# A change to a kernel

A Trainium2 kernel in raw Bass. Each change is traced through the code before it is run; then its result is given, and at the end why.

## The inputs

From the reference program:

~~~python
kernel_name = 'mk_dlrm_tower_d1_rec_r8_39e909'
~~~

The reference program's inputs, by name, type and shape:

~~~text
r_gnn_feature: float32 [1024, 128]
ids: int32 [1024, 33]
tbl_0: float32 [125000, 128]
tbl_1: float32 [1250, 128]
tbl_2: float32 [1000, 128]
tbl_3: float32 [1250, 128]
tbl_4: float32 [12500, 128]
tbl_5: float32 [1250, 128]
tbl_6: float32 [12500, 128]
tbl_7: float32 [12500, 128]
tbl_8: float32 [1250, 128]
tbl_9: float32 [1250, 128]
tbl_10: float32 [1250, 128]
tbl_11: float32 [12500, 128]
tbl_12: float32 [12500, 128]
tbl_13: float32 [12500, 128]
tbl_14: float32 [1250, 128]
tbl_15: float32 [12500, 128]
tbl_16: float32 [12500, 128]
tbl_17: float32 [1000, 128]
tbl_18: float32 [1250, 128]
tbl_19: float32 [1250, 128]
tbl_20: float32 [1250, 128]
tbl_21: float32 [1000, 128]
tbl_22: float32 [1000, 128]
tbl_23: float32 [1000, 128]
tbl_24: float32 [1250, 128]
tbl_25: float32 [1250, 128]
tbl_26: float32 [1000, 128]
tbl_27: float32 [1000, 128]
tbl_28: float32 [1250, 128]
tbl_29: float32 [1000, 128]
tbl_30: float32 [1250, 128]
tbl_31: float32 [1000, 128]
tbl_32: float32 [1000, 128]
W_top1: float32 [384, 512]
b_top1: float32 [512]
W_top2: float32 [512, 256]
b_top2: float32 [256]
W_top3: float32 [256, 1]
L0_rec_attn_W: float32 [128, 128]
L0_rec_attn_b: float32 [128]
~~~

## The kernel

This version passes the check below.

~~~python
import concourse.bass as bass
from concourse import mybir
from contextlib import ExitStack
FP32 = mybir.dt.float32
FP32R = mybir.dt.float32r
BF16 = mybir.dt.bfloat16
I32 = mybir.dt.int32
ALU = mybir.AluOpType
ACT = mybir.ActivationFunctionType
AX = mybir.AxisListType
class Tile:
    def __init__(self, loop, ahead):
        self.loop, self.ahead = loop, ahead
    def __add__(self, n):
        return Tile(self.loop, self.ahead + n)
    def __sub__(self, n):
        return Tile(self.loop, self.ahead - n)
    def times(self, each, more=0):
        if isinstance(self.loop, int):
            return (self.loop + self.ahead) * each + more
        return self.loop * each + (self.ahead * each + more)
    def odd(self):
        return (self.loop + self.ahead) % 2
    def below(self, n):
        return isinstance(self.loop, int) and self.loop + self.ahead < n
def afm_tower(nc, gnn, ids, tables, w1, b1, w2, b2, w3, attn_w, attn_b, out):
    P = 128
    B, D = gnn.shape
    F = len(tables)
    T = B // P
    K = (F - 1) // 2
    FX = F + K
    PAIRS = K * F
    HALF = PAIRS // 2
    GROUPS = 4
    STEPS = P // GROUPS
    H1, H2 = w1.shape[1], w2.shape[1]
    K1, M1, K2, M2 = w1.shape[0] // P, H1 // P, H2 and H1 // P, H2 // P
    NATIVE = 1
    SPLIT = GROUPS - NATIVE
    FB = 4
    FU = 2 * FB
    FUNITS = -(-F // FU)
    I = F - 1
    AUNITS = I // FU
    QS = P // I
    Q = range(QS)
    YB = 512 // I
    YS = 2 * YB
    YR = P // YS
    FIELD_BUFS = 2
    jobs = {s: [] for s in range(STEPS)}
    for c in range(AUNITS):
        jobs[(4, 5, 8, 9)[c]].append(("attn_t", c))
    for c in range(FUNITS):
        jobs[STEPS - 4 - FUNITS + c].append(("x_t", c))
    for n in range(YR):
        jobs[11 + 2 * n].append(("fields", n))
    for n in range(3):
        jobs[(18, 20, 21)[n]].append(("mlp", n))
    COUNT = {"attn_t": AUNITS, "fields": YR, "mlp": 3, "x_t": FUNITS}
    ATTN_STEPS = {2: (0, (0, 1)), 3: (0, (2, 3)), 6: (1, (0, 1)), 7: (1, (2, 3))}
    RING = 3
    units = []
    for s in range(STEPS):
        if s == STEPS - 1:
            units += [None] * (-(len(units) + GROUPS) % RING)
        units += [("sample", s * GROUPS + j) for j in range(GROUPS)] + jobs[s]
    place = {u: n for n, u in enumerate(units) if u}
    ctx = ExitStack()
    with ctx:
        def sb(name, shape, dt=FP32):
            return ctx.enter_context(nc.sbuf_tensor(name, shape, dt))
        def pb(name, shape):
            return ctx.enter_context(nc.psum_tensor(name, shape, FP32))
        def sem(name):
            return ctx.enter_context(nc.semaphore(name))
        ids_all = sb("ids_all", [P, T, F], I32)
        ids_now = sb("ids_now", [P, F], I32)
        ids_seen = sb("ids_seen", [P, 1], I32)
        x_rows = sb("x_rows", [P, F, D])
        xt = sb("xt", [D, 2, P, FX])
        inner = sb("inner", [D, 2, GROUPS * PAIRS])
        inner_hi = sb("inner_hi", [D, 2, SPLIT * PAIRS], FP32R)
        inner_lo = sb("inner_lo", [D, 2, SPLIT * PAIRS], FP32R)
        fm = sb("fm", [P, 2, GROUPS * PAIRS])
        gnn_blocks = sb("gnn_blocks", [P, GROUPS, STEPS, STEPS])
        x_fields = sb("x_fields", [P, FIELD_BUFS, YS // QS, D])
        exp_pairs = sb("exp_pairs", [P, F * FX])
        exp_folded = sb("exp_folded", [P, K, I])
        attn_rows = sb("attn_rows", [P, I // 2, QS, I])
        attn_t = sb("attn_t", [P, I, P])
        weighted = sb("weighted", [D, YS, I])
        w1_sb = sb("w1_sb", [P, K1 - 1, H1])
        w2_sb = sb("w2_sb", [P, K2, H2])
        w3_sb = sb("w3_sb", [P, M2])
        b1_sb = sb("b1_sb", [P, M1])
        b2_sb = sb("b2_sb", [P, M2])
        attn_wt = sb("attn_wt", [D, P])
        attn_wt_hi = sb("attn_wt_hi", [D, P], FP32R)
        attn_wt_lo = sb("attn_wt_lo", [D, P], FP32R)
        attn_b_sb = sb("attn_b_sb", [P, 1])
        gnn_t = sb("gnn_t", [P, B])
        pooled = sb("pooled", [D, P])
        pooled100 = sb("pooled100", [D, P])
        h1 = sb("h1", [P, M1, P])
        h2 = sb("h2", [P, M2, P])
        y_row = sb("y_row", [1, P])
        ident = sb("ident", [P, P])
        zeros = sb("zeros", [P, HALF], BF16)
        quarter = sb("quarter", [P, QS])
        neg_max = sb("neg_max", [P, 1])
        exp_sum = sb("exp_sum", [P, 1])
        inv_sum = sb("inv_sum", [P, 1])
        inv_quarter = sb("inv_quarter", [P, QS])
        gnn_rows = x_fields[:, 0, 0:T, :]
        attn_w_rows = x_fields[:, 1, 0, :]
        ring = [pb(f"ring{i}", [P, 2, 512]) for i in range(RING)]
        scores = pb("scores", [P, 2, 512])
        def banks(unit):
            return ring[place[unit] % RING]
        scores_v = scores[:, :, 0:HALF]
        table_rows = nc.dram_tensor("x_dram", (B, F, D), FP32, kind="Internal").ap()
        s_ids = sem("ids_loaded")
        s_ids_now = sem("ids_now_copied")
        s_gather = [sem(f"rows_gathered{c}") for c in range(FUNITS)]
        s_store = sem("rows_stored")
        s_fields = [sem(f"fields_loaded{i}") for i in range(FIELD_BUFS)]
        s_small = sem("small_inputs_loaded")
        s_weights = sem("mlp_weights_loaded")
        s_const = sem("constants_made")
        s_zero = sem("dve_zeros_made")
        s_setup_t = sem("setup_transposed")
        s_setup = sem("setup_copied")
        s_blocks = sem("gnn_blocks_written")
        s_inner = sem("split_inner_ready")
        s_native = sem("native_inner_ready")
        s_hi = sem("inner_hi_ready")
        s_lo = sem("inner_lo_ready")
        s_hidden = sem("hidden_ready")
        s_fm = sem("fm_ready")
        s_red = sem("step_reduced")
        s_max = sem("max_ready")
        s_exp = sem("exp_ready")
        s_inv = sem("softmax_chain")
        s_attn = sem("attn_rows_ready")
        s_filled = {k: sem(f"{k}_filled") for k in ("attn_t", "fields", "mlp", "x_t")}
        s_emptied = {k: sem(f"{k}_emptied") for k in ("attn_t", "fields", "mlp", "x_t")}
        s_weighted = sem("weighted_ready")
        s_pooled = sem("pooled_summed")
        s_pooled100 = sem("pooled_scaled")
        s_out = sem("out_stored")
        def rows_here(eng, t, units):
            for c in units:
                n = 16 * min(FU, F - FU * c)
                eng.wait_ge(s_gather[c], t.times(n, n))
        def taken_out(t, unit):
            kind, n = unit
            if kind == "sample":
                return s_fm, t.times(P, n + 1)
            if kind == "fields":
                return s_weighted, t.times(YR, n + 1)
            return s_emptied[kind], t.times(COUNT[kind], n + 1)
        block = ctx.enter_context(nc.Block())
        def step(t, s):
            return (t, s) if s < STEPS else (t + 1, s - STEPS)
        def tiles(eng, body):
            body(Tile(0, 0), False, True)
            with eng.Fori(0, T - 2) as loop:
                body(Tile(loop, 1), True, True)
            body(Tile(0, T - 1), True, False)
        @block.sync
        def _(sp):
            sp.dma_start(ids_all[:], ids.rearrange("(t p) f -> p t f", p=P)).then_inc(s_ids, 16)
            sp.dma_start(attn_w_rows, attn_w).then_inc(s_small, 16)
            sp.dma_start(gnn_rows, gnn.rearrange("(t p) a -> p t a", p=P)).then_inc(s_small, 16)
            sp.dma_start(attn_b_sb[:], attn_b.rearrange("(a n) -> a n", n=1), allow_slow_non_contiguous=True).then_inc(s_small, 16)
            sp.dma_start(w1_sb[:], w1[0:2 * P, :].rearrange("(k p) n -> p k n", p=P)).then_inc(s_weights, 16)
            sp.dma_start(h1[:].rearrange("p m b -> p (m b)"), w1[2 * P:3 * P, :]).then_inc(s_weights, 16)
            sp.dma_start(w2_sb[:], w2.rearrange("(k p) n -> p k n", p=P)).then_inc(s_weights, 16)
            sp.dma_start(w3_sb[:], w3.rearrange("(k p) n -> p (k n)", p=P), allow_slow_non_contiguous=True).then_inc(s_weights, 16)
            sp.dma_start(b1_sb[:], b1.rearrange("(m p) -> p m", p=P), allow_slow_non_contiguous=True).then_inc(s_weights, 16)
            sp.dma_start(b2_sb[:], b2.rearrange("(m p) -> p m", p=P), allow_slow_non_contiguous=True).then_inc(s_weights, 16)
            def store_rows(t):
                sp.wait_ge(s_filled["x_t"], t.times(FUNITS, FUNITS))
                sp.dma_start(table_rows[bass.ds(t.times(P), P), :, :], x_rows[:]).then_inc(s_store, 16)
            def load_fields(t, r):
                rows = table_rows[bass.ds(t.times(P, r * YS), YS), :, :].rearrange("(s q) f d -> q f s d", q=QS)
                for q in Q:
                    sp.dma_start(x_fields[q * I:(q + 1) * I, r % FIELD_BUFS], rows[q, 1:F])\
                        .then_inc(s_fields[r % FIELD_BUFS], 16)
            def after(t, store):
                for r in range(YR):
                    if r == 0:
                        sp.wait_ge(s_store, t.times(16, 16))
                    if r < FIELD_BUFS and not t.below(1):
                        last = [n for n in range(YR) if n % FIELD_BUFS == r][-1]
                        sp.wait_ge(s_filled["fields"], t.times(YR, last + 1 - YR))
                    if r >= FIELD_BUFS:
                        sp.wait_ge(s_filled["fields"], t.times(YR, r - FIELD_BUFS + 1))
                    load_fields(t, r)
                if store:
                    store_rows(t + 2)
            store_rows(Tile(0, 0))
            store_rows(Tile(0, 1))
            sp.wait_ge(s_setup, 3)
            after(Tile(0, 0), True)
            with sp.Fori(0, T - 3) as loop:
                after(Tile(loop, 1), True)
            after(Tile(0, T - 2), False)
            after(Tile(0, T - 1), False)
            sp.wait_ge(s_store, 16 * T)
            sp.wait_ge(s_out, 16 * T)
        @block.gpsimd
        def _(pool):
            def gather(t, first=False):
                if not first:
                    pool.wait_ge(s_ids_now, t.times(2))
                    rows_here(pool, t - 1, range(FUNITS))
                    pool.wait_ge(s_filled["x_t"], t.times(FUNITS))
                    pool.wait_ge(s_store, t.times(16))
                nc.gpsimd.tensor_copy(ids_now[:], ids_all[:, bass.ds(t.times(1), 1), :].rearrange("p t f -> p (t f)"))\
                    .then_inc(s_ids_now, 1)
                pool.wait_ge(s_ids_now, t.times(2, 1))
                nc.gpsimd.tensor_tensor(ids_seen[:], ids_now[:, 0:1], ids_now[:, 1:2], ALU.add).then_inc(s_ids_now, 1)
                for f in range(F):
                    nc.gpsimd.indirect_dma_start(
                        out=x_rows[:, f, :], out_offset=None, in_=tables[f],
                        in_offset=bass.IndirectOffsetOnAxis(ap=ids_now[:, f:f + 1], axis=0),
                    ).then_inc(s_gather[f // FU], 16)
            nc.gpsimd.memset(ident[:], 1.0).then_inc(s_const, 1)
            pool.wait_ge(s_const, 1)
            nc.gpsimd.affine_select(out=ident[:], in_=ident[:], compare_op=ALU.is_equal, fill=0.0, base=0,
                                    pattern=[[-1, P]], channel_multiplier=1).then_inc(s_const, 1)
            pool.wait_ge(s_const, 2)
            pool.wait_ge(s_ids, 16)
            gather(Tile(0, 0), first=True)
            with pool.Fori(0, T - 1) as loop:
                gather(Tile(loop, 1))
        @block.scalar
        def _(act):
            def relus(t, s, j):
                act.wait_ge(s_hidden, t.times(P, s * GROUPS + j + 1))
                if j == 0 and not (s < 2 and t.below(1)):
                    act.wait_ge(s_red, t.times(STEPS, s - 1))
                dst = fm[:, s % 2, j * PAIRS:(j + 1) * PAIRS].rearrange("p (h n) -> p h n", h=2)
                nc.scalar.activation(dst, banks(("sample", s * GROUPS + j))[:, :, 0:HALF], ACT.Relu,
                                     bias=attn_b_sb[:, 0:1]).then_inc(s_fm, 1)
            def round_inner(t, s):
                act.wait_ge(s_inner, t.times(STEPS, s + 1))
                if not (t.below(1) and s < 2):
                    act.wait_ge(s_hidden, t.times(P, (s - 1) * GROUPS))
                nc.scalar.copy(inner_hi[:, s % 2, :], inner[:, s % 2, NATIVE * PAIRS:]).then_inc(s_hi, 1)
            def exps(t):
                act.wait_ge(s_max, t.times(1, 1))
                first = exp_pairs[:, 1:2]
                dst = bass.AP(tensor=first.tensor, offset=first.offset,
                              ap=[first.ap[0], [K // 2, 2], [1, K // 2], [FX + 1, F]])
                nc.scalar.activation(dst, scores_v.rearrange("b h (k i) -> b h k i", i=F), ACT.Exp,
                                     bias=neg_max[:, 0:1], accum_out=exp_sum[:, 0:1]).then_inc(s_exp, 1)
            def attn(t, half, samples):
                if half == 0:
                    act.wait_ge(s_inv, t.times(4, 4))
                    src = exp_folded[:]
                else:
                    act.wait_ge(s_filled["attn_t"], t.times(AUNITS, AUNITS // 2))
                    src = exp_pairs[:].rearrange("b (i c) -> b i c", c=FX)[:, K:I, 1:F]
                for q in samples:
                    last = nc.scalar.activation(attn_rows[:, :, q, :], src, ACT.Copy, scale=inv_quarter[:, q:q + 1])
                last.then_inc(s_attn, 1)
            def evacuate(t, job):
                kind, c = job
                src = banks(job)
                act.wait_ge(s_filled[kind], t.times(COUNT[kind], c + 1))
                if kind in ("attn_t", "x_t"):
                    n = min(FU, (F if kind == "x_t" else I) - FU * c)
                    h = -(-n // FB)
                    src = src[:, 0:h, 0:min(n, FB) * P].rearrange("p h (f b) -> p (h f) b", b=P)
                if kind == "attn_t":
                    last = nc.scalar.copy(attn_t[:, FU * c:FU * c + n, :], src)
                if kind == "x_t":
                    for at in (0, F)[:1 + (FU * c < K)]:
                        dst = xt[:, bass.ds(t.odd(), 1), :, at + FU * c:at + FU * c + n]\
                            .rearrange("d o b f -> d f (o b)")
                        last = nc.scalar.copy(dst, src)
                if kind == "mlp" and c < 2:
                    m, b, h = ((M1, b1_sb, h1), (M2, b2_sb, h2))[c]
                    for i in range(m):
                        last = nc.scalar.activation(h[:, i, :], src[:, 0, i * P:(i + 1) * P],
                                                    ACT.Relu, bias=b[:, i:i + 1])
                if kind == "mlp" and c == 2:
                    if not t.below(1):
                        act.wait_ge(s_out, t.times(16))
                    last = nc.scalar.copy(y_row[:], src[0:1, 0, 0:P])
                last.then_inc(s_emptied[kind], 1)
                if kind == "mlp" and c == 2:
                    act.wait_ge(s_emptied[kind], t.times(3, 3))
                    act.dma_start(out[bass.ds(t.times(P), P), :].rearrange("b n -> n b"), y_row[:]).then_inc(s_out, 16)
            def tile(t, before, behind):
                for s in range(STEPS):
                    relus(t, s, 0)
                    if before and s == 1:
                        exps(t - 1)
                    for j in range(1, GROUPS):
                        relus(t, s, j)
                    if s < STEPS - 2 or behind:
                        round_inner(*step(t, s + 2))
                    if before and s in ATTN_STEPS:
                        attn(t - 1, *ATTN_STEPS[s])
                    for job in jobs[s]:
                        if job[0] == "x_t" and behind:
                            evacuate(t + 1, job)
                        if job[0] in ("attn_t", "mlp") and before:
                            evacuate(t - 1, job)
            act.wait_ge(s_small, 48)
            act.wait_ge(s_weights, 96)
            act.wait_ge(s_setup, 3)
            nc.scalar.copy(attn_wt_hi[:], attn_wt[:]).then_inc(s_setup, 1)
            for c in range(FUNITS):
                evacuate(Tile(0, 0), ("x_t", c))
            for s in range(2):
                round_inner(Tile(0, 0), s)
            tiles(act, tile)
            exps(Tile(0, T - 1))
            for s in range(STEPS):
                if s in ATTN_STEPS:
                    attn(Tile(0, T - 1), *ATTN_STEPS[s])
                for job in jobs[s]:
                    if job[0] in ("attn_t", "mlp"):
                        evacuate(Tile(0, T - 1), job)
        @block.vector
        def _(dve):
            def product(t, s, first, n):
                x = xt[:, bass.ds(t.odd(), 1), first * STEPS + s:(first + n - 1) * STEPS + s + 1:STEPS, :]\
                    .rearrange("d o g f -> d (o g) f")
                lo = x[:, :, 0:F]
                part, sample, field = lo.ap
                lo = bass.AP(tensor=lo.tensor, offset=lo.offset, ap=[part, sample, [0, K], field])
                hi = x[:, :, 1:1 + F]
                hi = bass.AP(tensor=hi.tensor, offset=hi.offset, ap=[part, sample, [1, K], field])
                dst = inner[:, s % 2, first * PAIRS:(first + n) * PAIRS]
                return nc.vector.tensor_tensor(dst.rearrange("d (g k f) -> d g k f", g=n, k=K), lo, hi, ALU.mult)
            def split_product(t, s):
                if not (t.below(1) and s < 2):
                    dve.wait_ge(s_lo, t.times(STEPS, s - 1))
                product(t, s, NATIVE, SPLIT).then_inc(s_inner, 1)
            def native_product(t, s):
                if not (t.below(1) and s < 2):
                    dve.wait_ge(s_hidden, t.times(P, (s - 2) * GROUPS + NATIVE))
                product(t, s, 0, NATIVE).then_inc(s_native, 1)
            def rest_of_inner(t, s):
                dve.wait_ge(s_hi, t.times(STEPS, s + 1))
                nc.vector.tensor_tensor(inner_lo[:, s % 2, :], inner[:, s % 2, NATIVE * PAIRS:],
                                        inner_hi[:, s % 2, :].bitcast(FP32), ALU.subtract).then_inc(s_lo, 1)
            def gnn_block(t):
                b = gnn_blocks[:].rearrange("a g s c -> a g (s c)")
                dst = b[:, :, 0:(STEPS - 1) * (STEPS + 1) + 1:STEPS + 1]
                src = gnn_t[:, bass.ds(t.times(P), P)].rearrange("a (g s) -> a g s", g=GROUPS)
                nc.vector.tensor_scalar(dst, src, 1.0, None, ALU.mult).then_inc(s_blocks, 1)
            def row_max(t):
                dve.wait_ge(s_red, (t + 1).times(STEPS))
                nc.vector.tensor_reduce(neg_max[:, 0:1], scores_v, AX.XY, ALU.max, negate=True)\
                    .then_inc(s_max, 1)
            def fold(t):
                dve.wait_ge(s_exp, t.times(1, 1))
                nc.vector.reciprocal(inv_sum[:, 0:1], exp_sum[:, 0:1]).then_inc(s_inv, 1)
                pairs = exp_pairs[:].rearrange("b (i c) -> b i c", c=FX)
                nc.vector.tensor_copy(exp_folded[:], pairs[:, 0:K, 1:F]).then_inc(s_inv, 1)
                dve.wait_ge(s_inv, t.times(4, 2))
                nc.vector.tensor_scalar(inv_quarter[:], quarter[:], inv_sum[:, 0:1], None, ALU.mult)\
                    .then_inc(s_inv, 1)
                far = exp_folded[:, :, K:I]
                nc.vector.tensor_tensor(far, far, pairs[:, K + 1:F, F:FX].rearrange("b j i -> b i j"), ALU.add)\
                    .then_inc(s_inv, 1)
            def weigh(t, r):
                dve.wait_ge(s_filled["fields"], t.times(YR, r + 1))
                x = xt[:, bass.ds(t.odd(), 1), YS * r:YS * r + YS, 0:I].rearrange("d o (h b) f -> d (o h) b f", h=2)
                y = banks(("fields", r))[:].rearrange("d h (b f) -> d h b f", f=I)
                w = weighted[:].rearrange("d (h b) f -> d h b f", h=2)
                nc.vector.tensor_tensor(w, y, x, ALU.mult).then_inc(s_weighted, 1)
                dve.wait_ge(s_weighted, t.times(YR, r + 1))
                nc.vector.tensor_reduce(pooled[:, YS * r:YS * r + YS], weighted[:], AX.X, ALU.add)\
                    .then_inc(s_pooled, 1)
                dve.wait_ge(s_pooled, t.times(YR, r + 1))
                if r == YR - 1:
                    nc.vector.tensor_scalar(pooled100[:], pooled[:], 100.0, None, ALU.mult)\
                        .then_inc(s_pooled100, 1)
            def tile(t, before, behind):
                for s in range(STEPS):
                    if s == STEPS - 2 and behind:
                        dve.wait_ge(s_emptied["x_t"], (t + 2).times(FUNITS))
                    if s < STEPS - 2 or behind:
                        split_product(*step(t, s + 2))
                    if s < STEPS - 1 or behind:
                        rest_of_inner(*step(t, s + 1))
                    if s < STEPS - 2 or behind:
                        native_product(*step(t, s + 2))
                    if before and s == 0:
                        row_max(t - 1)
                        gnn_block(t)
                    if before and s == 1:
                        fold(t - 1)
                    for job in jobs[s]:
                        if job[0] == "fields" and before:
                            weigh(t - 1, job[1])
            nc.vector.memset(gnn_blocks[:], 0.0).then_inc(s_zero, 1)
            nc.vector.memset(exp_pairs[:], 0.0).then_inc(s_zero, 1)
            nc.vector.memset(zeros[:], 0.0).then_inc(s_zero, 1)
            dve.wait_ge(s_const, 2)
            nc.vector.tensor_reduce(quarter[:], ident[:].rearrange("p (n q) -> p q n", q=QS), AX.X, ALU.add)\
                .then_inc(s_zero, 1)
            dve.wait_ge(s_setup_t, 1)
            nc.vector.tensor_copy(gnn_t[:].rearrange("a (h b) -> a h b", h=2), ring[0][:]).then_inc(s_setup, 1)
            dve.wait_ge(s_setup_t, 2)
            nc.vector.tensor_copy(attn_wt[:], ring[1][:, 0, 0:P]).then_inc(s_setup, 2)
            dve.wait_ge(s_setup, 4)
            nc.vector.tensor_tensor(attn_wt_lo[:], attn_wt[:], attn_wt_hi[:].bitcast(FP32), ALU.subtract)\
                .then_inc(s_setup, 1)
            dve.wait_ge(s_zero, 4)
            dve.wait_ge(s_weights, 96)
            nc.vector.tensor_tensor(w1_sb[:, 0, :], w1_sb[:, 0, :], h1[:].rearrange("p m b -> p (m b)"), ALU.add).then_inc(s_setup, 1)
            gnn_block(Tile(0, 0))
            dve.wait_ge(s_emptied["x_t"], FUNITS)
            split_product(Tile(0, 0), 0)
            native_product(Tile(0, 0), 0)
            rest_of_inner(Tile(0, 0), 0)
            split_product(Tile(0, 0), 1)
            native_product(Tile(0, 0), 1)
            tiles(dve, tile)
            row_max(Tile(0, T - 1))
            fold(Tile(0, T - 1))
            for s in range(STEPS):
                for job in jobs[s]:
                    if job[0] == "fields":
                        weigh(Tile(0, T - 1), job[1])
        @block.tensor
        def _(pe):
            def claim(t, unit, before, behind):
                n = place[unit] - RING
                while n >= 0:
                    old = units[n]
                    there = old and (old[0] == "sample" or (behind if old[0] == "x_t" else before))
                    if there:
                        of = t if old[0] == "sample" else t + 1 if old[0] == "x_t" else t - 1
                        pe.wait_ge(*taken_out(of, old))
                        return
                    n -= RING
                if not t.below(1):
                    assert units[n][0] == "sample"
                    pe.wait_ge(*taken_out(t - 1, units[n]))
            def hidden_of(t, s, before, behind):
                pe.wait_ge(s_native, t.times(STEPS, s + 1))
                for j in range(GROUPS):
                    unit = ("sample", s * GROUPS + j)
                    claim(t, unit, before, behind)
                    if j == NATIVE:
                        pe.wait_ge(s_lo, t.times(STEPS, s + 1))
                    for h in range(2):
                        dst = banks(unit)[:, h, 0:HALF]
                        if j < NATIVE:
                            at = j * PAIRS + h * HALF
                            last = nc.tensor.matmul(dst, attn_wt[:], inner[:, s % 2, at:at + HALF],
                                                    start=True, stop=True)
                            continue
                        at = (j - NATIVE) * PAIRS + h * HALF
                        hi, lo = inner_hi[:, s % 2, at:at + HALF], inner_lo[:, s % 2, at:at + HALF]
                        nc.tensor.matmul(dst, attn_wt_lo[:], hi, start=True, stop=False)
                        nc.tensor.matmul(dst, attn_wt_hi[:], lo, start=False, stop=False)
                        last = nc.tensor.matmul(dst, attn_wt_hi[:], hi, start=False, stop=True)
                    last.then_inc(s_hidden, 1)
            def open_scores(t):
                if not t.below(1):
                    pe.wait_ge(s_exp, t.times(1))
                for h in range(2):
                    nc.tensor.matmul(scores[:, h, 0:HALF], zeros[:, 0:P], zeros[:], start=True, stop=False,
                                     skip_group_check=True)
            def reduce_step(t, s):
                if s == 0:
                    open_scores(t)
                    pe.wait_ge(s_blocks, t.times(1, 1))
                pe.wait_ge(s_fm, t.times(P, (s + 1) * GROUPS))
                for h in range(2):
                    for j in range(GROUPS):
                        at = j * PAIRS + h * HALF
                        last = nc.tensor.matmul(scores[32 * j:32 * j + 32, h, 0:HALF], gnn_blocks[:, j, s, :],
                                                fm[:, s % 2, at:at + HALF], start=False, stop=s == STEPS - 1,
                                                skip_group_check=True)
                last.then_inc(s_red, 1)
            def transpose_x(t, c):
                rows_here(pe, t, [c])
                for n in range(min(FU, F - FU * c)):
                    last = nc.tensor.transpose(banks(("x_t", c))[:, n // FB, n % FB * P:(n % FB + 1) * P],
                                               x_rows[:, FU * c + n, :], ident[:])
                last.then_inc(s_filled["x_t"], 1)
            def work(t, job):
                kind, c = job
                bank = banks(job)
                if kind == "attn_t":
                    pe.wait_ge(s_attn, t.times(len(ATTN_STEPS), 2 * (1 + c // (AUNITS // 2))))
                    for n in range(FU):
                        row = attn_rows[:, (FU * c + n) % (I // 2), :, :].rearrange("b q j -> b (q j)")
                        last = nc.tensor.transpose(bank[:, n // FB, n % FB * P:(n % FB + 1) * P], row, ident[:])
                if kind == "fields":
                    if c == 0:
                        pe.wait_ge(s_emptied["attn_t"], t.times(AUNITS, AUNITS))
                    buf, loads = c % FIELD_BUFS, len(range(c % FIELD_BUFS, YR, FIELD_BUFS))
                    pe.wait_ge(s_fields[buf], t.times(loads * 16 * QS, (c // FIELD_BUFS + 1) * 16 * QS))
                    for n in range(YS // QS):
                        at = c * YS + n * QS
                        rhs = attn_t[:, :, at:at + QS].rearrange("p i b -> p b i")
                        h, to = divmod(n * QS * I, 512)
                        last = nc.tensor.matmul(bank[:, h, to:to + QS * I], x_fields[:, buf, n, :], rhs,
                                                start=True, stop=True)
                if kind == "mlp":
                    g = gnn_t[:, bass.ds(t.times(P), P)]
                    w, ins, m_of = ((w1_sb, (g, pooled100[:]), M1),
                                    (w2_sb, [h1[:, k, :] for k in range(K2)], M2),
                                    (w3_sb, [h2[:, k, :] for k in range(M2)], 1))[c]
                    if c == 0:
                        pe.wait_ge(s_pooled100, t.times(1, 1))
                    else:
                        pe.wait_ge(s_emptied[kind], t.times(3, c))
                    for m in range(m_of):
                        for k, z in enumerate(ins):
                            cols = w[:, k, m * P:(m + 1) * P] if c < 2 else w[:, k:k + 1]
                            dst = bank[:, 0, m * P:(m + 1) * P] if c < 2 else bank[0:1, 0, 0:P]
                            last = nc.tensor.matmul(dst, cols, z, start=k == 0, stop=k == len(ins) - 1)
                last.then_inc(s_filled[kind], 1)
            def tile(t, before, behind):
                for s in range(STEPS):
                    hidden_of(t, s, before, behind)
                    for job in jobs[s]:
                        if job[0] == "x_t" and behind:
                            claim(t, job, before, behind)
                            transpose_x(t + 1, job[1])
                        if job[0] != "x_t" and before:
                            claim(t, job, before, behind)
                            work(t - 1, job)
                    if s > 0:
                        reduce_step(t, s - 1)
                    elif before:
                        reduce_step(t - 1, STEPS - 1)
            pe.wait_ge(s_const, 2)
            pe.wait_ge(s_small, 48)
            for i in range(T):
                last = nc.tensor.transpose(ring[0][:, i // 4, i % 4 * P:(i % 4 + 1) * P], gnn_rows[:, i, :], ident[:])
            last.then_inc(s_setup_t, 1)
            nc.tensor.transpose(ring[1][:, 0, 0:P], attn_w_rows, ident[:]).then_inc(s_setup_t, 1)
            pe.wait_ge(s_setup, 6)
            pe.wait_ge(s_weights, 96)
            for c in range(FUNITS):
                if c >= RING:
                    pe.wait_ge(s_emptied["x_t"], c - RING + 1)
                transpose_x(Tile(0, 0), c)
            pe.wait_ge(s_emptied["x_t"], FUNITS)
            pe.wait_ge(s_zero, 4)
            tiles(pe, tile)
            reduce_step(Tile(0, T - 1), STEPS - 1)
            tail = [job for s in range(STEPS) for job in jobs[s] if job[0] != "x_t"]
            for n, job in enumerate(tail):
                same = [old for old in tail[:n] if place[old] % RING == place[job] % RING]
                if same:
                    pe.wait_ge(*taken_out(Tile(0, T - 1), same[-1]))
                else:
                    pe.wait_ge(s_fm, T * P)
                work(Tile(0, T - 1), job)
def kernel(**inputs):
    import numpy as _np
    import concourse.bacc as _bacc
    from concourse import mybir as _mybir
    from concourse.bass_utils import run_bass_kernel_spmd as _run
    nc = _bacc.Bacc("TRN2", target_bir_lowering=False, num_devices=1)
    arrays = {}
    def given(name):
        a = _np.ascontiguousarray(inputs[name])
        arrays[f"in_{name}"] = a
        return nc.dram_tensor(f"in_{name}", a.shape, _mybir.dt.from_np(a.dtype), kind="ExternalInput").ap()
    fields = inputs["ids"].shape[1]
    args = [given("r_gnn_feature"), given("ids"), [given(f"tbl_{f}") for f in range(fields)]]
    args += [given(n) for n in ("W_top1", "b_top1", "W_top2", "b_top2", "W_top3", "L0_rec_attn_W", "L0_rec_attn_b")]
    out = nc.dram_tensor("out_y", (inputs["ids"].shape[0], 1), FP32, kind="ExternalOutput").ap()
    afm_tower(nc, *args, out)
    r = _run(nc, [arrays], core_ids=[0])
    return r.results[0]["out_y"]
~~~

## The check

Each version is built for the chip and then run in the instruction-level simulator with its race detector on. The run must end, and the outputs must be finite and agree with the reference within bounds. A version can fail by a data race, a semaphore race, a deadlock, NaN or inf, wrong values, a read of memory that it has not written, or a refusal by the build. The simulator fills memory that was never written with NaN and refuses most reads of bytes that still belong to an earlier tile.

## Change 1, to the kernel above

~~~diff
--- before.py
+++ after.py
@@ -51,15 +51,16 @@
     FIELD_BUFS = 2
     jobs = {s: [] for s in range(STEPS)}
     for c in range(AUNITS):
-        jobs[(4, 5, 8, 9)[c]].append(("attn_t", c))
+        jobs[(6, 7, 12, 13)[c]].append(("attn_t", c))
     for c in range(FUNITS):
-        jobs[STEPS - 4 - FUNITS + c].append(("x_t", c))
+        jobs[STEPS - 5 - FUNITS + c].append(("x_t", c))
     for n in range(YR):
-        jobs[11 + 2 * n].append(("fields", n))
+        jobs[14 + n].append(("fields", n))
     for n in range(3):
         jobs[(18, 20, 21)[n]].append(("mlp", n))
     COUNT = {"attn_t": AUNITS, "fields": YR, "mlp": 3, "x_t": FUNITS}
-    ATTN_STEPS = {2: (0, (0, 1)), 3: (0, (2, 3)), 6: (1, (0, 1)), 7: (1, (2, 3))}
+    ATTN_STEPS = {(2, 8)[half] + q: (half, q) for half in range(2) for q in Q}
+    REPEAT_STEPS = {STEPS - 5 + c: c for c in range(K // FU)}
     RING = 3
     units = []
     for s in range(STEPS):
@@ -143,6 +144,7 @@
         s_max = sem("max_ready")
         s_exp = sem("exp_ready")
         s_inv = sem("softmax_chain")
+        s_repeat = sem("fields_repeated")
         s_attn = sem("attn_rows_ready")
         s_filled = {k: sem(f"{k}_filled") for k in ("attn_t", "fields", "mlp", "x_t")}
         s_emptied = {k: sem(f"{k}_emptied") for k in ("attn_t", "fields", "mlp", "x_t")}
@@ -258,16 +260,21 @@
                               ap=[first.ap[0], [K // 2, 2], [1, K // 2], [FX + 1, F]])
                 nc.scalar.activation(dst, scores_v.rearrange("b h (k i) -> b h k i", i=F), ACT.Exp,
                                      bias=neg_max[:, 0:1], accum_out=exp_sum[:, 0:1]).then_inc(s_exp, 1)
-            def attn(t, half, samples):
+            def attn(t, half, q):
                 if half == 0:
-                    act.wait_ge(s_inv, t.times(4, 4))
+                    if q == 0:
+                        act.wait_ge(s_inv, t.times(4, 4))
                     src = exp_folded[:]
                 else:
-                    act.wait_ge(s_filled["attn_t"], t.times(AUNITS, AUNITS // 2))
+                    if q == 0:
+                        act.wait_ge(s_filled["attn_t"], t.times(AUNITS, AUNITS // 2))
                     src = exp_pairs[:].rearrange("b (i c) -> b i c", c=FX)[:, K:I, 1:F]
-                for q in samples:
-                    last = nc.scalar.activation(attn_rows[:, :, q, :], src, ACT.Copy, scale=inv_quarter[:, q:q + 1])
-                last.then_inc(s_attn, 1)
+                nc.scalar.activation(attn_rows[:, :, q, :], src, ACT.Copy, scale=inv_quarter[:, q:q + 1])\
+                    .then_inc(s_attn, 1)
+            def repeat(t, c):
+                act.wait_ge(s_emptied["x_t"], t.times(FUNITS, c + 1))
+                x = xt[:, bass.ds(t.odd(), 1), :, :].rearrange("d o b f -> d (o b) f")
+                nc.scalar.copy(x[:, :, F + FU * c:F + FU * c + FU], x[:, :, FU * c:FU * c + FU]).then_inc(s_repeat, 1)
             def evacuate(t, job):
                 kind, c = job
                 src = banks(job)
@@ -279,10 +286,8 @@
                 if kind == "attn_t":
                     last = nc.scalar.copy(attn_t[:, FU * c:FU * c + n, :], src)
                 if kind == "x_t":
-                    for at in (0, F)[:1 + (FU * c < K)]:
-                        dst = xt[:, bass.ds(t.odd(), 1), :, at + FU * c:at + FU * c + n]\
-                            .rearrange("d o b f -> d f (o b)")
-                        last = nc.scalar.copy(dst, src)
+                    dst = xt[:, bass.ds(t.odd(), 1), :, FU * c:FU * c + n].rearrange("d o b f -> d f (o b)")
+                    last = nc.scalar.copy(dst, src)
                 if kind == "mlp" and c < 2:
                     m, b, h = ((M1, b1_sb, h1), (M2, b2_sb, h2))[c]
                     for i in range(m):
@@ -305,6 +310,8 @@
                         relus(t, s, j)
                     if s < STEPS - 2 or behind:
                         round_inner(*step(t, s + 2))
+                    if behind and s in REPEAT_STEPS:
+                        repeat(t + 1, REPEAT_STEPS[s])
                     if before and s in ATTN_STEPS:
                         attn(t - 1, *ATTN_STEPS[s])
                     for job in jobs[s]:
@@ -318,6 +325,8 @@
             nc.scalar.copy(attn_wt_hi[:], attn_wt[:]).then_inc(s_setup, 1)
             for c in range(FUNITS):
                 evacuate(Tile(0, 0), ("x_t", c))
+                if c < K // FU:
+                    repeat(Tile(0, 0), c)
             for s in range(2):
                 round_inner(Tile(0, 0), s)
             tiles(act, tile)
@@ -389,6 +398,7 @@
                 for s in range(STEPS):
                     if s == STEPS - 2 and behind:
                         dve.wait_ge(s_emptied["x_t"], (t + 2).times(FUNITS))
+                        dve.wait_ge(s_repeat, (t + 2).times(K // FU))
                     if s < STEPS - 2 or behind:
                         split_product(*step(t, s + 2))
                     if s < STEPS - 1 or behind:
@@ -421,6 +431,7 @@
             nc.vector.tensor_tensor(w1_sb[:, 0, :], w1_sb[:, 0, :], h1[:].rearrange("p m b -> p (m b)"), ALU.add).then_inc(s_setup, 1)
             gnn_block(Tile(0, 0))
             dve.wait_ge(s_emptied["x_t"], FUNITS)
+            dve.wait_ge(s_repeat, K // FU)
             split_product(Tile(0, 0), 0)
             native_product(Tile(0, 0), 0)
             rest_of_inner(Tile(0, 0), 0)
~~~

### Trace

1. The diff, hunk by hunk.
   - Schedule: attn_t moves to steps 6, 7, 12, 13; x_t moves one step earlier; fields move to 14 + n. `ATTN_STEPS` gets one entry per (half, q), and `REPEAT_STEPS` is new.
   - `s_repeat` is a new semaphore.
   - `attn` does one q per call and increments `s_attn` for every q. The `s_inv` and `s_filled` waits are made only at q == 0.
   - `repeat` copies xt columns FU*c.. to F + FU*c..
   - `evacuate` of x_t writes only the first copy.
   - ACT calls `repeat` in `tile` and in setup.
   - DVE waits on `s_repeat` at step 30 and in setup.

2. Sizes. `(4, 5, 8, 9)[c]` and the 128-wide transposes fit I = 32: F = 33, K = 16, FX = 49, PAIRS = 528, HALF = 264, QS = 4, YS = 32, YR = 4, AUNITS = 4, FUNITS = 5. `gnn_t` filled from two 512-wide banks gives B = 1024, T = 8. New schedule: x_t at 22..26, fields at 14..17, repeats at 27 and 28. `ATTN_STEPS` is {2,3,4,5: half 0, q 0..3; 8,9,10,11: half 1, q 0..3}, length 8.

3. Repeat, columns and readers. c = 0 writes 33..40 and c = 1 writes 41..48, the same 16 columns that the removed second copy wrote. The source columns 0..15 come from x_t 0 and 1, and `act.wait_ge(s_emptied["x_t"], t.times(FUNITS, c + 1))` covers them. DVE's first reads follow `dve.wait_ge(s_repeat, K // FU)` = 2 in setup. Within tile t, `(t + 2).times(K // FU)` at step 30 equals 2 from setup plus 2 per tile through t + 1. The counts match, and the operands are SBUF to SBUF on ScalarE, which is legal.

4. Could the repeat wait hang? At ACT step 28, `repeat` follows `round_inner` of step 30, which needs `s_inner` from DVE step 28. DVE waits on `s_repeat` only at step 30. No cycle appears.

5. Does x_t, one step earlier, overwrite xt still being read? Evacuation of t + 1 at step 22 writes the half that `weigh(t - 1, r)` read, the last time at step 17. PE reuses the bank of fields 3 only after `s_weighted` reaches its count, and that increment is on the multiply that reads xt. ACT's relus of later steps wait on `s_hidden` from those matmuls. The read is ordered before the write.

6. Fields at consecutive steps. Fields 0 at PE step 14 waits for `s_emptied["attn_t"]` = 4 per tile, raised by ACT at step 13, whose source PE filled at step 13. Loads 2 and 3 wait for `s_filled["fields"]` 1 and 2. DVE issues `rest_of_inner` for step 15 before `weigh` at step 14, so PE is not starved while it waits for `s_weighted`.

7. The `s_attn` count. The increment is now one per q: 4 per half and 8 per tile. The waiter in `work` is not in the diff: `pe.wait_ge(s_attn, t.times(len(ATTN_STEPS), 2 * (1 + c // (AUNITS // 2))))`. The tile stride follows to 8, but the offset stays 2 for c = 0, 1 and 4 for c = 2, 3. All of half 0 needs 4 and all of half 1 needs 8. Each transpose reads `attn_rows[:, row, :, :]`, so all four q. Is the short wait covered elsewhere?

8. Inside `tiles`. attn_t 0 at step 6 has place 28 (28 samples before it), so `claim` looks at unit 25, a sample of step 6, and waits `s_fm` to t*128 + 26. ACT issued that relu after `attn` q = 3 at step 5. The Trainium skill's PSUM page calls ScalarE's queue strict FIFO and says an increment attached to an engine instruction fires at completion; the passing code likewise put its increment on the last of two activations. attn_t 2 has place 54, and unit 51 is sample 49 of step 12, after `attn` at step 11. Here the claim closes the gap, for tiles 0..6.

9. The tail, for tile 7, does not use `claim`. For the first job, attn_t 0, `same` is empty, so PE waits `s_fm` ≥ T*P = 1024. The last relu raises that, before `exps(Tile(0, T - 1))` and before any `attn` of tile 7. Then `work` waits `s_attn` ≥ 7*8 + 2 = 58. Tiles 0..6 gave 56, so q = 0 and q = 1 of half 0 bring 58.

10. What follows 58? PE transposes rows 0..7 of `attn_rows`, all 128 columns, while ACT still has the activations writing `attn_rows[:, :, 2, :]` and `[:, :, 3, :]` to run, with no wait between. Nothing else on PE's path depends on q = 2 or 3: the bank wait is 1024 on `s_fm`, already past. The write and the read of the same SBUF bytes are unordered.

11. attn_t 2 in the tail waits only for 60, which is all of half 0. Its bank (54 % 3 = 0) was last used by attn_t 1 (33 % 3 = 0), so PE also waits for that evacuation at ACT's s = 7, before half 1 is issued at s = 8. The transposes of rows 0..7 then run beside the half 1 writes, and may read half 0 data. This is the same fault again, with wrong values possible behind it.

12. Does something earlier fail first? Half 1, q = 0 waits for `s_filled["attn_t"]` t*4 + 2 before overwriting half 0 rows, and PE raises it at step 7. The later q follow on the same queue. Half 0 of the next tile writes at step 2, long after attn_t 2 and 3 were evacuated at 12 and 13 by ACT itself. No deadlock is seen in the tail, since 58 and 60 are reached.

13. Forecast: tiles 0..6 are ordered by the bank claims, but in the tail the unchanged offsets 2 and 4 let PE read `attn_rows` unordered with ACT's q = 2 and 3 writes. The lack of order holds on every schedule, so a data race is expected to be reported, ahead of any wrong values.

Verdict before the run: it fails with a data race (chance of passing: 4 in 100).

### Result

The version failed with a data race.

~~~text
RaceCondition: Single-core race (core 0)
READ(attn_rows) without proper synchronization with prior op WRITE(attn_rows) which is Activation instruction #1488, but this READ is only synchronized with Activation instructions through #1487.
Prior Instruction I-2208 : ACT Activation out=[dt.float32@attn_rows_set+64:[[2048, 128], [128, 16], [1, 32]]] in=[dt.float32@exp_folded_set:[[512, 128], [1, 512]], 0, dt.float32@inv_quarter_set+2:[[4, 128], [1, 1]], 0] func=ActivationFunctionType.Copy  update:S[attn_rows_ready]++1
Current Instruction I-7997 :  PE Matmult wait:S[attn_rows_ready]>=58 out=[dt.float32@ring1_set:[[1024, 128], [1, 128]]] in=[dt.float32@ident_set:[[128, 128], [1, 128]], dt.float32@attn_rows_set:[[2048, 128], [1, 128]]] start_tensor_calc=True stop_tensor_calc=True is_transpose=True tile_size=(128, 128) tile_position=(0, 0) 
~~~

## Trying a fix

Steps 7, 9 and 10 hold. In `work`, 7*8 + 2 = 58 certifies q = 0 and 1; ACT #1488, writing `attn_rows` from +64, is q = 2. The offset must count QS increments per half, giving 60 and 64; this also cures step 11.

~~~diff
--- before.py
+++ after.py
@@ -508,5 +508,5 @@
                 bank = banks(job)
                 if kind == "attn_t":
-                    pe.wait_ge(s_attn, t.times(len(ATTN_STEPS), 2 * (1 + c // (AUNITS // 2))))
+                    pe.wait_ge(s_attn, t.times(len(ATTN_STEPS), QS * (1 + c // (AUNITS // 2))))
                     for n in range(FU):
                         row = attn_rows[:, (FU * c + n) % (I // 2), :, :].rearrange("b q j -> b (q j)")
~~~

With QS = 4 the wait asks for 4 or 8 increments beyond eight per earlier tile, so each transpose follows all four writes of its half. The larger counts could only hang if ACT needed later PE work first. Half 0 needs only `s_inv`, and half 1 needs attn_t 0 and 1, which wait for half 0 alone. In the loop ACT raises them at steps 5 and 11, before PE's 6 and 12. A fault hidden elsewhere remains the main risk. Chance of passing: 92 in 100.

The patched version passed the check.

The run confirms that 60 and 64 leave no race and no deadlock in the simulator; the patched version was not run on a chip. The patch cures the fault, keeps the whole change and gives up no overlap that was safe. The forecast's "wait for half 0 alone" is false: attn_t 0 and 1 also wait on `s_fm` for their banks, as in `pe.wait_ge(s_fm, T * P)`. That wait is met as well.

## Why change 1 failed

A count waited on for another engine's writes must cover every write that is read, unless another wait already orders the read after that write, as the bank claims do inside the loop; the rule comes from the code and the message. Before the change, each half gave two increments, each on the last of two activations, so an offset of 2 meant a whole half. A chip would likely be harmed too (not run): nothing in the code holds PE back at 58, and the Trainium skill's architecture overview says engines synchronize only through semaphores.

The trace in hindsight. The forecast was right. Step 9 decided it, and step 10 names the q = 2 write that the message reports. The message confirms step 2's inferred sizes: `[2048, 128]` is 16 × 4 × 32, and the waited count fits T = 8; `ring1` fits place 28 in step 8. The fault of step 11, attn_t 2 waiting for 60, is not named by the message; the patched version waits for 64 there and lacks it. The patched version keeps the repeat and schedule hunks, so steps 3 to 6 are consistent with its pass.

To carry over. When a change makes a producer increment a semaphore more often, recompute both the stride and the offset of every waiter, and test the tail separately where a bank claim that covered a short wait inside the loop is absent.
